# A change to a kernel

A Trainium2 kernel in Tile for eight cores. Each change is traced through the code before it is run; then its result is given, and at the end why.

## The inputs

From the reference program:

~~~python
kernel_name = 'mk_seq_postln_d1_jaxref_r4_12b041'
~~~

The reference program's inputs, by name, type and shape, before any split over the cores:

~~~text
L0_attn_x: bfloat16 [4, 1024, 512]
L0_attn_Wq: bfloat16 [512, 512]
L0_attn_Wk: bfloat16 [512, 32]
L0_attn_Wv: bfloat16 [512, 32]
L0_attn_Wo: bfloat16 [512, 512]
L0_attn_bo: bfloat16 [512]
L0_ffn_gate_w: bfloat16 [512, 1536]
L0_ffn_up_w: bfloat16 [512, 1536]
L0_ffn_down_w: bfloat16 [1536, 512]
L0_ffn_gate_scale: bfloat16 [1536]
L0_ffn_up_scale: bfloat16 [1536]
L0_ffn_down_scale: bfloat16 [512]
~~~

## The kernel

This version passes the check below.

~~~python
from contextlib import ExitStack
import numpy as np
import ml_dtypes
import concourse.bass as bass
import concourse.tile as tile
from concourse import mybir
BF = mybir.dt.bfloat16
F32 = mybir.dt.float32
U16 = mybir.dt.uint16
ALU = mybir.AluOpType
ACT = mybir.ActivationFunctionType
AX = mybir.AxisListType
BIG = -1.0e9
GROUPS = [list(range(8))]
def input_shard_spec():
    return {
        "L0_attn_x": (("core_a", "core_b"), None, None),
        "L0_ffn_gate_w": ("core_a", ("core_b", "hbm")),
        "L0_ffn_up_w": ("core_a", ("core_b", "hbm")),
        "L0_ffn_down_w": (("core_b", "hbm"), "core_a"),
        "L0_ffn_gate_scale": (("core_b", "hbm"),),
        "L0_ffn_up_scale": (("core_b", "hbm"),),
        "L0_ffn_down_scale": ("core_a",),
    }
def _bf(a):
    return np.ascontiguousarray(np.asarray(a, np.float32).astype(ml_dtypes.bfloat16))
def _tables():
    pos = np.arange(-128, 1024).astype(np.float32)
    inv = np.exp(-np.log(np.float32(10000.0)) * (np.arange(0, 16, 2).astype(np.float32) / 16))
    th = pos[None, :] * inv.astype(np.float32)[:, None]
    cos = np.ones((32, 1152), np.float32)
    sin = np.zeros((32, 1152), np.float32)
    cos[0:8] = np.cos(th)
    cos[8:16] = np.cos(th)
    sin[0:8] = -np.sin(th)
    sin[8:16] = np.sin(th)
    cs = np.stack([np.tile(cos, (4, 1)), np.tile(sin, (4, 1))], axis=1)
    swap = np.zeros((128, 128), np.float32)
    for p in range(128):
        d = p % 32
        q = p + 8 if d < 8 else (p - 8 if d < 16 else p)
        swap[q, p] = 1.0
    ident = np.eye(128, dtype=np.float32)
    r = np.arange(32)
    low = np.where(r[:, None] <= r[None, :], BIG, 0.0)
    high = np.where(r[:, None] > r[None, :], BIG, 0.0)
    strips = np.tile(np.concatenate([low.T, high.T], axis=1), (4, 1))
    win0 = np.zeros((2, 128, 160), np.float32)
    for h in range(2):
        for t in range(4):
            w = np.zeros((32, 160), np.float32)
            w[:, 0:32] = low.T
            w[:, 128:160] = high.T
            if h == 0:
                w[:, : 128 - 32 * t] = BIG
            win0[h, 32 * t:32 * t + 32] = w
    mcon = np.zeros((128, 16), np.float32)
    for t in range(4):
        for j in range(16):
            k = 16 * (t % 2) + j
            mcon[32 * t:32 * t + 32, j] = high[k] if t < 2 else low[k]
            if t == 0 and j == 0:
                mcon[0:32, 0] = BIG
    sel = np.zeros((128, 5, 128), np.float32)
    for t in range(4):
        sel[32 * t:32 * t + 16, t, :] = 1.0
        sel[32 * t:32 * t + 16, 4, 32 * t:32 * t + 32] = 1.0
        for k in range(1, 32):
            sel[32 * (k // 16) + 16 + k % 16, t, 96 + k] = 1.0
        for k in range(32):
            sel[64 + 32 * (k // 16) + 16 + k % 16, 4, 32 * t + k] = 1.0
    sel0 = np.stack([sel, sel])
    for t in range(4):
        for c in range(4):
            if c < 3 - t:
                sel0[0, 16, t, 32 * c:32 * c + 32] = 1.0
    sel0[0, 16, 4, :] = 1.0
    blk = np.zeros((128, 4), np.float32)
    for t in range(4):
        blk[32 * t:32 * t + 32, t] = 1.0
    first = np.concatenate([ident, swap, blk], axis=1)
    static = np.concatenate([strips, mcon, sel.reshape(128, -1)], axis=1)
    dyn = np.concatenate([win0, sel0.reshape(2, 128, -1)], axis=2)
    dyn = np.transpose(dyn, (1, 0, 2)).reshape(128, -1)
    return _bf(cs.reshape(128, -1)), _bf(first), _bf(static), _bf(dyn)
def kernel(tc, ins, outs):
    nc = tc.nc
    out = outs[0]
    x = ins["L0_attn_x"]
    cs_np, fi_np, st_np, dy_np = _tables()
    cs_d = nc.inline_tensor(cs_np, name="cs_tab")
    fi_d = nc.inline_tensor(fi_np, name="fi_tab")
    st_d = nc.inline_tensor(st_np, name="st_tab")
    dy_d = nc.inline_tensor(dy_np, name="dy_tab")
    NST = st_np.shape[1]
    NDY = dy_np.shape[1] // 2
    pid = nc.sync.partition_id()
    half = pid % 2
    with (
        tc.sbuf_pool(name="const", bufs=1) as cp,
        tc.sbuf_pool(name="work", bufs=2) as wp,
        tc.psum_pool(name="psS", bufs=3) as psS,
        tc.psum_pool(name="psA", bufs=2) as psA,
        tc.psum_pool(name="psF", bufs=2) as psF,
        tc.psum_pool(name="psY", bufs=1) as psY,
        ExitStack() as stack,
    ):
        nhalf = cp.tile([128, 1], F32, name="nhalf")
        nc.gpsimd.memset(nhalf[:], -0.5)
        warm = cp.tile([128, 1], F32, name="warm")
        nc.gpsimd.memset(warm[:], 1.0)
        warm2 = cp.tile([128, 1], F32, name="warm2")
        nc.gpsimd.tensor_tensor(warm2[:], warm[:], nhalf[:], op=ALU.pow)
        warm3 = cp.tile([128, 1], F32, name="warm3")
        nc.scalar.activation(warm3[:], warm[:], ACT.Exp)
        xs = cp.tile([128, 5, 512], BF, name="xs")
        x0 = x[0]
        fi = cp.tile([128, 260], BF, name="fi")
        nc.scalar.dma_start(out=fi[:], in_=fi_d[:, :])
        wraw = cp.tile([128, 2304], BF, name="wraw")
        nc.scalar.dma_start(out=wraw[:, 0:768].rearrange("p (c i) -> p c i", c=2),
                            in_=ins["L0_ffn_gate_w"].rearrange("(c p) i -> p c i", p=128))
        nc.scalar.dma_start(out=wraw[:, 768:1536].rearrange("p (c i) -> p c i", c=2),
                            in_=ins["L0_ffn_up_w"].rearrange("(c p) i -> p c i", p=128))
        scl = cp.tile([128, 1024], BF, name="scl")
        nc.scalar.dma_start(out=scl[:, 0:384], in_=ins["L0_ffn_gate_scale"][:].partition_broadcast(128))
        nc.scalar.dma_start(out=scl[:, 384:768], in_=ins["L0_ffn_up_scale"][:].partition_broadcast(128))
        nc.sync.dma_start(out=xs[:, 0, :], in_=x0[bass.ds(half * 384, 128), :])
        for k in range(2):
            nc.sync.dma_start(
                out=xs[:, 1 + 2 * k:3 + 2 * k, :],
                in_=x0[bass.ds(half * 512 + 256 * k, 256), :].rearrange("(n p) c -> p n c", p=128))
        wk = cp.tile([128, 4, 32], BF, name="wk")
        nc.sync.dma_start(out=wk[:], in_=ins["L0_attn_Wk"].rearrange("(c p) o -> p c o", p=128))
        wq = cp.tile([128, 4, 512], BF, name="wq")
        nc.sync.dma_start(out=wq[:], in_=ins["L0_attn_Wq"].rearrange("(c p) o -> p c o", p=128))
        cs = cp.tile([128, 2, 640], BF, name="cs")
        nc.sync.dma_start(out=cs[:], in_=cs_d[:, :].rearrange("p (a t) -> p a t", a=2)[:, :, bass.ds(half * 512, 640)])
        dy = cp.tile([128, NDY], BF, name="dy")
        nc.sync.dma_start(out=dy[:], in_=dy_d[:, bass.ds(half * NDY, NDY)])
        st = cp.tile([128, NST], BF, name="st")
        nc.sync.dma_start(out=st[:], in_=st_d[:, :])
        nc.sync.dma_start(out=wraw[:, 1536:2304].rearrange("p (c i) -> p c i", c=3),
                          in_=ins["L0_ffn_down_w"].rearrange("(c p) i -> p c i", p=128))
        nc.sync.dma_start(out=scl[:, 768:1024], in_=ins["L0_ffn_down_scale"][:].partition_broadcast(128))
        wv = cp.tile([128, 4, 32], BF, name="wv")
        nc.sync.dma_start(out=wv[:], in_=ins["L0_attn_Wv"].rearrange("(c p) o -> p c o", p=128))
        wo = cp.tile([128, 4, 512], BF, name="wo")
        nc.sync.dma_start(out=wo[:], in_=ins["L0_attn_Wo"].rearrange("(c p) o -> p c o", p=128))
        bo = cp.tile([128, 512], BF, name="bo")
        nc.sync.dma_start(out=bo[:], in_=ins["L0_attn_bo"][:].partition_broadcast(128))
        ident, swap, blkb = fi[:, 0:128], fi[:, 128:256], fi[:, 256:260]
        strips = st[:, 0:64].rearrange("p (a k) -> p a k", a=2)
        mcon = st[:, 64:80]
        sel = st[:, 80:720].rearrange("p (s k) -> p s k", s=5)
        win0 = dy[:, 0:160]
        sel0 = dy[:, 160:800].rearrange("p (s k) -> p s k", s=5)
        blk = cp.tile([128, 4], F32, name="blk")
        nc.vector.tensor_copy(blk[:], blkb)
        every = cp.tile([128, 4, 8, 512], BF, name="every")
        wgu = cp.tile([128, 8, 1536], BF, name="wgu")
        wdn = cp.tile([128, 8, 768], BF, name="wdn")
        cc = stack.enter_context(tc.collective(replica_groups=GROUPS, shared_outs=[wgu[:], wdn[:], every[:]], sems=6))
        xT = cp.tile([128, 4, 640], BF, name="xT")
        def xpose(n):
            pt = psA.tile([128, 4, 128], BF, name="pt", tag="A")
            for c in range(4):
                nc.tensor.transpose(pt[:, c, :], xs[:, n, c * 128:(c + 1) * 128], ident)
            (nc.vector.tensor_copy if n % 2 else nc.scalar.copy)(xT[:, :, n * 128:(n + 1) * 128], pt[:])
        def rope(dst, src_ps, cosv, sinv, shape):
            n = int(np.prod(shape))
            v = (lambda a: a) if len(shape) == 1 else (lambda a: a.rearrange("p (g t) -> p g t", g=shape[0]))
            raw = wp.tile([128, n], BF, name=f"raw{n}")
            nc.scalar.copy(raw[:], src_ps)
            rp = psY.tile([128, 512], F32, name="rp", tag="Y")
            nc.tensor.matmul(rp[:, 0:n], lhsT=swap, rhs=raw[:], start=True, stop=True)
            t1 = wp.tile([128, n], BF, name=f"t1{n}")
            nc.vector.tensor_tensor(v(t1[:]), v(raw[:]), cosv, op=ALU.mult)
            t2 = wp.tile([128, n], BF, name=f"t2{n}")
            nc.vector.tensor_tensor(v(t2[:]), v(rp[:, 0:n]), sinv, op=ALU.mult)
            nc.vector.tensor_tensor(dst, v(t1[:]), v(t2[:]), op=ALU.add)
        wk4 = cp.tile([128, 4, 4, 32], BF, name="wk4")
        kT = cp.tile([128, 640], BF, name="kT")
        kTz = cp.tile([128, 4, 640], BF, name="kTz")
        qT = cp.tile([128, 4, 4, 128], BF, name="qT")
        va = cp.tile([128, 17, 33], BF, name="va")
        vb = cp.tile([128, 4, 4, 33], BF, name="vb")
        def kproj(a, n):
            kp = psF.tile([128, 512], F32, name="kp", tag="F")
            for c in range(4):
                nc.tensor.matmul(kp[:, 0:n], lhsT=wk4[:, c].rearrange("p a b -> p (a b)"),
                                 rhs=xT[:, c, a:a + n], start=(c == 0), stop=(c == 3))
            rope(kT[:, a:a + n], kp[:, 0:n], cs[:, 0, a:a + n], cs[:, 1, a:a + n], (n,))
            for h in range(4):
                nc.scalar.activation(kTz[:, h, a:a + n], kT[:, a:a + n], ACT.Copy, scale=blk[:, h:h + 1])
        def qproj(b):
            qp = psF.tile([128, 4, 128], F32, name="qp", tag="F")
            s = slice(128 + 128 * b, 256 + 128 * b)
            for g in range(4):
                for c in range(4):
                    nc.tensor.matmul(qp[:, g, :], lhsT=wq[:, c, g * 128:(g + 1) * 128], rhs=xT[:, c, s],
                                     start=(c == 0), stop=(c == 3), skip_group_check=True)
            bc = lambda a: a.unsqueeze(1).to_broadcast([128, 4, 128])
            rope(qT[:, b], qp[:].rearrange("p g t -> p (g t)"), bc(cs[:, 0, s]), bc(cs[:, 1, s]), (4, 128))
        def vproj(w0, w1):
            vp = psF.tile([128, 9, 32], F32, name="vp", tag="F")
            for w in range(w0, w1):
                for c in range(4):
                    nc.tensor.matmul(vp[:, w - w0, :], lhsT=xT[:, c, 32 * w:32 * w + 128], rhs=wv[:, c, :],
                                     start=(c == 0), stop=(c == 3), skip_group_check=True)
            nc.scalar.copy(va[:, w0:w1, 0:32], vp[:, 0:w1 - w0, :])
        wexp = cp.tile([128, 2304], BF, name="wexp")
        wsum = cp.tile([128, 2304], F32, name="wsum")
        wmag = cp.tile([128, 2304], BF, name="wmag")
        wrnd = cp.tile([128, 2304], BF, name="wrnd")
        wmine = cp.tile([128, 2304], BF, name="wmine")
        def quantize(a, n):
            s = slice(a, a + n)
            nc.vector.tensor_scalar(wexp[:, s].bitcast(U16), wraw[:, s].bitcast(U16), 0x7F80, None, op0=ALU.bitwise_and)
            nc.vector.tensor_scalar(wmag[:, s], wexp[:, s], 2.0 ** -6, 1.5 * 2.0 ** 20, op0=ALU.max, op1=ALU.mult)
            nc.gpsimd.tensor_tensor(wsum[:, s], wraw[:, s], wmag[:, s], op=ALU.add)
            nc.gpsimd.tensor_tensor(wrnd[:, s], wsum[:, s], wmag[:, s], op=ALU.subtract)
        def scale(a, n, sc, c, eng):
            v = lambda t: t[:, a:a + n].rearrange("p (c i) -> p c i", c=c)
            eng.tensor_tensor(v(wmine), v(wrnd), sc.unsqueeze(1).to_broadcast([128, c, n // c]), op=ALU.mult)
        def send_weights(k):
            a, n, dst = ((0, 1536, wgu), (1536, 768, wdn))[k]
            i = cc.remote_dma_broadcast_einops(dst[:], wmine[:, a:a + n], remote_sem=cc.sems[k], repeat="R p f -> S p R f")
            cc.wait_inc(cc.sems[k], i, acquire=[dst[:]])
        nc.vector.tensor_copy(wk4[:], wk[:].unsqueeze(2).to_broadcast([128, 4, 4, 32]))
        xpose(0)
        xpose(1)
        quantize(0, 768)
        quantize(768, 768)
        kproj(0, 256)
        qproj(0)
        for n in range(2, 5):
            xpose(n)
        nc.vector.tensor_scalar(scl[:, 384:768], scl[:, 384:768], 0.5, None, op0=ALU.mult)
        scale(0, 768, scl[:, 0:384], 2, nc.vector)
        scale(768, 768, scl[:, 384:768], 2, nc.vector)
        send_weights(0)
        quantize(1536, 768)
        scale(1536, 768, scl[:, 768:1024], 3, nc.gpsimd)
        send_weights(1)
        mpads = []
        for i in range(2):
            mp = cp.tile([128, 16, 32], BF, name=f"mp{i}")
            nc.gpsimd.memset(mp[:, :, 0:16], 0.0)
            nc.gpsimd.tensor_copy(mp[:, :, 16:32], mcon.unsqueeze(1).to_broadcast([128, 16, 16]))
            mpads.append(mp)
        xb = cp.tile([128, 4, 512], BF, name="xb")
        wgv = wgu[:].rearrange("p s (m c i) -> p s m c i", m=2, c=2)
        wdv = wdn[:].rearrange("p s (c i) -> p s c i", c=3)
        OT = cp.tile([128, 4, 4, 128], BF, name="OT")
        x1T = cp.tile([128, 4, 512], BF, name="x1T")
        x1 = cp.tile([128, 4, 512], BF, name="x1")
        hT = cp.tile([128, 12, 512], BF, name="hT")
        Ds = {}
        def attn_max(b):
            mp = mpads[b % 2]
            mpf = mp[:].rearrange("p h s -> p (h s)")
            for i0 in range(0, 16, 3):
                nh = min(3, 16 - i0)
                S = psS.tile([128, 512], F32, name="S", tag="S")
                Sv = S[:, 0:160 * nh].rearrange("p (h k) -> p h k", h=nh)
                if b == 0:
                    nc.tensor.matmul(Sv, lhsT=ident, rhs=win0.unsqueeze(1).to_broadcast([128, nh, 160]),
                                     start=True, stop=False, skip_group_check=True)
                else:
                    nc.tensor.matmul(
                        S[:, 0:160 * nh].rearrange("p (h a k) -> p h a k", h=nh, k=32)[:, :, 0:5:4, :], lhsT=ident,
                        rhs=strips.unsqueeze(1).to_broadcast([128, nh, 2, 32]),
                        start=True, stop=False, skip_group_check=True)
                for i in range(i0, i0 + nh):
                    g, h = i // 4, i % 4
                    for t in range(4):
                        w0 = 128 * b + 32 * t
                        nc.tensor.matmul(Sv[32 * t:32 * t + 32, i - i0, :], lhsT=qT[:, b, g, 32 * t:32 * t + 32],
                                         rhs=kTz[:, h, w0:w0 + 160], start=False, stop=(i == i0 + nh - 1),
                                         tile_position=(0, 32 * t), skip_group_check=True)
                nc.vector.tensor_reduce(mpf[:, 33 * i0:33 * (i0 + nh - 1) + 1:33], Sv, axis=AX.X, op=ALU.max, negate=True)
            D = wp.tile([128, 16, 32], BF, name="D")
            nc.vector.transpose(D[:].rearrange("p h q -> p (h q)"), mpf)
            Ds[b] = D
        def attn_out(b):
            Df = Ds[b][:].rearrange("p h q -> p (h q)")
            pm = wp.tile([128, 5, 512], BF, name="pm")
            sl = sel0 if b == 0 else sel
            for u in (4, 0, 1, 2, 3):
                T = psS.tile([128, 512], F32, name="T", tag="S")
                Tv = T[:].rearrange("p (g h q) -> p g h q", g=4, h=4)
                nc.tensor.matmul(T[:], lhsT=sl[:, u, :], rhs=Df, start=True, stop=False, skip_group_check=True)
                for h in range(4):
                    if u < 4:
                        w0 = 128 * b + 32 * u
                        nc.tensor.matmul(Tv[:, :, h, :], lhsT=kTz[:, h, w0 + 32:w0 + 160],
                                         rhs=qT[:, b, :, 32 * u:32 * u + 32], start=False, stop=(h == 3),
                                         skip_group_check=True)
                    else:
                        for t in range(4):
                            w0 = 128 * b + 32 * t
                            nc.tensor.matmul(Tv[32 * t:32 * t + 32, :, h, :], lhsT=kTz[:, h, w0:w0 + 32],
                                             rhs=qT[:, b, :, 32 * t:32 * t + 32], start=False, stop=(h == 3),
                                             tile_position=(0, 32 * t), skip_group_check=True)
                nc.scalar.activation(pm[:, u, :], T[:], ACT.Exp, scale=32.0 ** -0.5)
            for tp in range(2):
                ov = psA.tile([128, 8, 33], F32, name="ov", tag="A")
                for t2 in range(2):
                    t = 2 * tp + t2
                    for g in range(4):
                        nc.tensor.matmul(ov[:, 4 * t2 + g, :], lhsT=pm[:, t, 128 * g:128 * g + 128],
                                         rhs=va[:, 4 * b + t + 1, :], start=True, stop=False, skip_group_check=True)
                        nc.tensor.matmul(ov[:, 4 * t2 + g, :], lhsT=pm[:, 4, 128 * g:128 * g + 128],
                                         rhs=vb[:, b, t, :], start=False, stop=True, skip_group_check=True)
                rz = wp.tile([128, 8, 1], F32, name="rz")
                nc.vector.reciprocal(rz[:], ov[:, :, 32:33])
                on = wp.tile([128, 4, 2, 32], BF, name="on")
                nc.vector.tensor_tensor(on[:].rearrange("p g t d -> p t g d"),
                                        ov[:, :, 0:32].rearrange("p (t g) d -> p t g d", t=2),
                                        rz[:].rearrange("p (t g) o -> p t g o", t=2).to_broadcast([128, 2, 4, 32]),
                                        op=ALU.mult)
                nc.vector.transpose(OT[:, b, :, 64 * tp:64 * tp + 64], on[:].rearrange("p g t d -> p g (t d)"))
        def layernorm(src_ps, dst, on_act):
            stt = wp.tile([128, 6], F32, name="stt")
            nc.vector.bn_stats(stt[:], src_ps)
            mv = wp.tile([128, 2], F32, name="mv")
            nc.vector.bn_aggr(mv[:], stt[:])
            ve = wp.tile([128, 1], F32, name="ve")
            nc.gpsimd.tensor_scalar(ve[:], mv[:, 1:2], 1e-5, None, op0=ALU.add)
            rs = wp.tile([128, 1], F32, name="rs")
            nc.gpsimd.tensor_tensor(rs[:], ve[:], nhalf[:], op=ALU.pow)
            if on_act:
                nb = wp.tile([128, 1], F32, name="nb")
                nc.gpsimd.tensor_scalar(nb[:], mv[:, 0:1], rs[:], -1.0, op0=ALU.mult, op1=ALU.mult)
                nc.scalar.activation(dst, src_ps, ACT.Identity, bias=nb[:], scale=rs[:])
            else:
                nc.vector.tensor_scalar(dst, src_ps, mv[:, 0:1], rs[:], op0=ALU.subtract, op1=ALU.mult)
        def outproj(b):
            yp = psA.tile([128, 512], F32, name="yp", tag="A")
            nc.tensor.matmul(yp[:], lhsT=ident, rhs=xb[:, b, :], start=True, stop=False)
            for g in range(4):
                nc.tensor.matmul(yp[:], lhsT=OT[:, b, g, :], rhs=wo[:, g, :],
                                 start=False, stop=(g == 3))
            layernorm(yp[:], x1[:, b, :], True)
            pt = psA.tile([128, 4, 128], BF, name="pt2", tag="A")
            for c in range(4):
                nc.tensor.transpose(pt[:, c, :], x1[:, b, c * 128:(c + 1) * 128], ident)
            nc.scalar.copy(x1T[:, :, b * 128:(b + 1) * 128], pt[:])
        def ffn(b):
            N = slice(128 * b, 128 * b + 128)
            for ip in range(6):
                fp = psF.tile([128, 2, 2, 128], F32, name="fp", tag="F")
                for m in range(2):
                    for i2 in range(2):
                        it = 2 * ip + i2
                        for c in range(4):
                            s = (c // 2) * 4 + it // 3
                            i0 = (it % 3) * 128
                            nc.tensor.matmul(fp[:, m, i2, :], lhsT=wgv[:, s, m, c % 2, i0:i0 + 128], rhs=x1T[:, c, N],
                                             start=(c == 0), stop=(c == 3), skip_group_check=True)
                th = wp.tile([128, 2, 128], F32, name="th")
                nc.scalar.activation(th[:], fp[:, 0], ACT.Tanh, scale=0.5)
                uu = wp.tile([128, 2, 128], BF, name="uu")
                nc.scalar.copy(uu[:], fp[:, 1])
                gg = wp.tile([128, 2, 128], BF, name="gg")
                nc.vector.scalar_tensor_tensor(gg[:], th[:], 1.0, fp[:, 0], op0=ALU.add, op1=ALU.mult)
                nc.vector.tensor_tensor(hT[:, 2 * ip:2 * ip + 2, N], gg[:], uu[:], op=ALU.mult)
            yp = psY.tile([128, 512], F32, name="y2p", tag="Y")
            for it in range(12):
                nc.tensor.matmul(yp[:].rearrange("p (a o) -> p a o", a=2), lhsT=hT[:, it, N],
                                 rhs=wdv[:, it // 3::4, it % 3, :],
                                 start=(it == 0), stop=(it == 11))
                if it == 7:
                    nc.tensor.matmul(yp[:], lhsT=ident, rhs=x1[:, b, :], start=False, stop=False)
            ob = wp.tile([128, 512], BF, name="ob")
            layernorm(yp[:], ob[:], False)
            i = cc.remote_dma_broadcast_einops(every[:, b], ob[:], remote_sem=cc.sems[2 + b], repeat="R p f -> S p R f")
            cc.wait_inc(cc.sems[2 + b], i, acquire=[every[:, b]])
            (nc.sync if b % 2 else nc.scalar).dma_start(
                out=out[:, :, :].rearrange("n s f -> (n s) f").rearrange("(r b p) f -> b p r f", r=8, b=4)[b], in_=every[:, b])
        nc.gpsimd.memset(va[:, :, 32:33], 1.0)
        attn_max(0)
        kproj(256, 384)
        qproj(1)
        vproj(0, 9)
        for t in range(4):
            nc.vector.tensor_scalar(vb[:, 0:2, t, :], va[:, 0:8:4, :], blk[:, t:t + 1], None, op0=ALU.mult)
        attn_max(1)
        for b in range(4):
            nc.gpsimd.tensor_tensor(xb[:, b, :], xs[:, 1 + b, :], bo[:], op=ALU.add)
        attn_out(0)
        outproj(0)
        qproj(2)
        vproj(9, 17)
        for t in range(4):
            nc.vector.tensor_scalar(vb[:, 2:4, t, :], va[:, 8:16:4, :], blk[:, t:t + 1], None, op0=ALU.mult)
        qproj(3)
        attn_max(2)
        attn_out(1)
        outproj(1)
        attn_max(3)
        attn_out(2)
        outproj(2)
        attn_out(3)
        outproj(3)
        for b in range(4):
            ffn(b)
~~~

## The check

Each version is built for the chip and then run in the instruction-level simulator with its race detector on. The run must end, and the outputs must be finite and agree with the reference within bounds. A version can fail by a data race, a semaphore race, a deadlock, NaN or inf, wrong values, a read of memory that it has not written, or a refusal by the build. The simulator fills memory that was never written with NaN and refuses most reads of bytes that still belong to an earlier tile. Tile gives a tile its slot at its first write; tiles of one tag take their slots in the order in which the code first writes them, while other ready work may be reordered; a deadlock over slots is found when the kernel is built.

## Change 1, to the kernel above

~~~diff
--- before.py
+++ after.py
@@ -54,45 +54,20 @@
             if h == 0:
                 w[:, : 128 - 32 * t] = BIG
             win0[h, 32 * t:32 * t + 32] = w
-    mcon = np.zeros((128, 16), np.float32)
-    for t in range(4):
-        for j in range(16):
-            k = 16 * (t % 2) + j
-            mcon[32 * t:32 * t + 32, j] = high[k] if t < 2 else low[k]
-            if t == 0 and j == 0:
-                mcon[0:32, 0] = BIG
-    sel = np.zeros((128, 5, 128), np.float32)
-    for t in range(4):
-        sel[32 * t:32 * t + 16, t, :] = 1.0
-        sel[32 * t:32 * t + 16, 4, 32 * t:32 * t + 32] = 1.0
-        for k in range(1, 32):
-            sel[32 * (k // 16) + 16 + k % 16, t, 96 + k] = 1.0
-        for k in range(32):
-            sel[64 + 32 * (k // 16) + 16 + k % 16, 4, 32 * t + k] = 1.0
-    sel0 = np.stack([sel, sel])
-    for t in range(4):
-        for c in range(4):
-            if c < 3 - t:
-                sel0[0, 16, t, 32 * c:32 * c + 32] = 1.0
-    sel0[0, 16, 4, :] = 1.0
     blk = np.zeros((128, 4), np.float32)
     for t in range(4):
         blk[32 * t:32 * t + 32, t] = 1.0
-    first = np.concatenate([ident, swap, blk], axis=1)
-    static = np.concatenate([strips, mcon, sel.reshape(128, -1)], axis=1)
-    dyn = np.concatenate([win0, sel0.reshape(2, 128, -1)], axis=2)
-    dyn = np.transpose(dyn, (1, 0, 2)).reshape(128, -1)
-    return _bf(cs.reshape(128, -1)), _bf(first), _bf(static), _bf(dyn)
+    first = np.concatenate([ident, swap, blk, strips], axis=1)
+    dyn = np.transpose(win0, (1, 0, 2)).reshape(128, -1)
+    return _bf(cs.reshape(128, -1)), _bf(first), _bf(dyn)
 def kernel(tc, ins, outs):
     nc = tc.nc
     out = outs[0]
     x = ins["L0_attn_x"]
-    cs_np, fi_np, st_np, dy_np = _tables()
+    cs_np, fi_np, dy_np = _tables()
     cs_d = nc.inline_tensor(cs_np, name="cs_tab")
     fi_d = nc.inline_tensor(fi_np, name="fi_tab")
-    st_d = nc.inline_tensor(st_np, name="st_tab")
     dy_d = nc.inline_tensor(dy_np, name="dy_tab")
-    NST = st_np.shape[1]
     NDY = dy_np.shape[1] // 2
     pid = nc.sync.partition_id()
     half = pid % 2
@@ -113,9 +88,14 @@
         nc.gpsimd.tensor_tensor(warm2[:], warm[:], nhalf[:], op=ALU.pow)
         warm3 = cp.tile([128, 1], F32, name="warm3")
         nc.scalar.activation(warm3[:], warm[:], ACT.Exp)
+        zero = cp.tile([128, 512], BF, name="zero")
+        nc.vector.memset(zero[:], 0.0)
+        zp = psY.tile([128, 512], F32, name="zp", tag="Y")
+        for i in range(9):
+            nc.tensor.matmul(zp[:], lhsT=zero[:, 0:128], rhs=zero[:], start=True, stop=True)
         xs = cp.tile([128, 5, 512], BF, name="xs")
         x0 = x[0]
-        fi = cp.tile([128, 260], BF, name="fi")
+        fi = cp.tile([128, 324], BF, name="fi")
         nc.scalar.dma_start(out=fi[:], in_=fi_d[:, :])
         wraw = cp.tile([128, 2304], BF, name="wraw")
         nc.scalar.dma_start(out=wraw[:, 0:768].rearrange("p (c i) -> p c i", c=2),
@@ -138,8 +118,6 @@
         nc.sync.dma_start(out=cs[:], in_=cs_d[:, :].rearrange("p (a t) -> p a t", a=2)[:, :, bass.ds(half * 512, 640)])
         dy = cp.tile([128, NDY], BF, name="dy")
         nc.sync.dma_start(out=dy[:], in_=dy_d[:, bass.ds(half * NDY, NDY)])
-        st = cp.tile([128, NST], BF, name="st")
-        nc.sync.dma_start(out=st[:], in_=st_d[:, :])
         nc.sync.dma_start(out=wraw[:, 1536:2304].rearrange("p (c i) -> p c i", c=3),
                           in_=ins["L0_ffn_down_w"].rearrange("(c p) i -> p c i", p=128))
         nc.sync.dma_start(out=scl[:, 768:1024], in_=ins["L0_ffn_down_scale"][:].partition_broadcast(128))
@@ -150,11 +128,8 @@
         bo = cp.tile([128, 512], BF, name="bo")
         nc.sync.dma_start(out=bo[:], in_=ins["L0_attn_bo"][:].partition_broadcast(128))
         ident, swap, blkb = fi[:, 0:128], fi[:, 128:256], fi[:, 256:260]
-        strips = st[:, 0:64].rearrange("p (a k) -> p a k", a=2)
-        mcon = st[:, 64:80]
-        sel = st[:, 80:720].rearrange("p (s k) -> p s k", s=5)
-        win0 = dy[:, 0:160]
-        sel0 = dy[:, 160:800].rearrange("p (s k) -> p s k", s=5)
+        strips = fi[:, 260:324].rearrange("p (a k) -> p a k", a=2)
+        win0 = dy[:]
         blk = cp.tile([128, 4], F32, name="blk")
         nc.vector.tensor_copy(blk[:], blkb)
         every = cp.tile([128, 4, 8, 512], BF, name="every")
@@ -167,11 +142,11 @@
             for c in range(4):
                 nc.tensor.transpose(pt[:, c, :], xs[:, n, c * 128:(c + 1) * 128], ident)
             (nc.vector.tensor_copy if n % 2 else nc.scalar.copy)(xT[:, :, n * 128:(n + 1) * 128], pt[:])
-        def rope(dst, src_ps, cosv, sinv, shape):
+        def rope(dst, src_ps, cosv, sinv, shape, scale):
             n = int(np.prod(shape))
             v = (lambda a: a) if len(shape) == 1 else (lambda a: a.rearrange("p (g t) -> p g t", g=shape[0]))
             raw = wp.tile([128, n], BF, name=f"raw{n}")
-            nc.scalar.copy(raw[:], src_ps)
+            nc.scalar.activation(raw[:], src_ps, ACT.Copy, scale=scale)
             rp = psY.tile([128, 512], F32, name="rp", tag="Y")
             nc.tensor.matmul(rp[:, 0:n], lhsT=swap, rhs=raw[:], start=True, stop=True)
             t1 = wp.tile([128, n], BF, name=f"t1{n}")
@@ -190,7 +165,7 @@
             for c in range(4):
                 nc.tensor.matmul(kp[:, 0:n], lhsT=wk4[:, c].rearrange("p a b -> p (a b)"),
                                  rhs=xT[:, c, a:a + n], start=(c == 0), stop=(c == 3))
-            rope(kT[:, a:a + n], kp[:, 0:n], cs[:, 0, a:a + n], cs[:, 1, a:a + n], (n,))
+            rope(kT[:, a:a + n], kp[:, 0:n], cs[:, 0, a:a + n], cs[:, 1, a:a + n], (n,), 1.0)
             for h in range(4):
                 nc.scalar.activation(kTz[:, h, a:a + n], kT[:, a:a + n], ACT.Copy, scale=blk[:, h:h + 1])
         def qproj(b):
@@ -201,7 +176,7 @@
                     nc.tensor.matmul(qp[:, g, :], lhsT=wq[:, c, g * 128:(g + 1) * 128], rhs=xT[:, c, s],
                                      start=(c == 0), stop=(c == 3), skip_group_check=True)
             bc = lambda a: a.unsqueeze(1).to_broadcast([128, 4, 128])
-            rope(qT[:, b], qp[:].rearrange("p g t -> p (g t)"), bc(cs[:, 0, s]), bc(cs[:, 1, s]), (4, 128))
+            rope(qT[:, b], qp[:].rearrange("p g t -> p (g t)"), bc(cs[:, 0, s]), bc(cs[:, 1, s]), (4, 128), 32.0 ** -0.5)
         def vproj(w0, w1):
             vp = psF.tile([128, 9, 32], F32, name="vp", tag="F")
             for w in range(w0, w1):
@@ -243,12 +218,6 @@
         quantize(1536, 768)
         scale(1536, 768, scl[:, 768:1024], 3, nc.gpsimd)
         send_weights(1)
-        mpads = []
-        for i in range(2):
-            mp = cp.tile([128, 16, 32], BF, name=f"mp{i}")
-            nc.gpsimd.memset(mp[:, :, 0:16], 0.0)
-            nc.gpsimd.tensor_copy(mp[:, :, 16:32], mcon.unsqueeze(1).to_broadcast([128, 16, 16]))
-            mpads.append(mp)
         xb = cp.tile([128, 4, 512], BF, name="xb")
         wgv = wgu[:].rearrange("p s (m c i) -> p s m c i", m=2, c=2)
         wdv = wdn[:].rearrange("p s (c i) -> p s c i", c=3)
@@ -256,22 +225,24 @@
         x1T = cp.tile([128, 4, 512], BF, name="x1T")
         x1 = cp.tile([128, 4, 512], BF, name="x1")
         hT = cp.tile([128, 12, 512], BF, name="hT")
-        Ds = {}
-        def attn_max(b):
-            mp = mpads[b % 2]
-            mpf = mp[:].rearrange("p h s -> p (h s)")
-            for i0 in range(0, 16, 3):
-                nh = min(3, 16 - i0)
+        Ps = {}
+        UNITS = ((0, 3), (3, 3), (6, 3), (9, 3), (12, 2), (14, 2))
+        def attn_scores(b):
+            nm = wp.tile([128, 16], F32, name="nm")
+            P = wp.tile([128, 16, 160], BF, name="P")
+            for i0, nh in UNITS:
                 S = psS.tile([128, 512], F32, name="S", tag="S")
                 Sv = S[:, 0:160 * nh].rearrange("p (h k) -> p h k", h=nh)
-                if b == 0:
-                    nc.tensor.matmul(Sv, lhsT=ident, rhs=win0.unsqueeze(1).to_broadcast([128, nh, 160]),
-                                     start=True, stop=False, skip_group_check=True)
-                else:
-                    nc.tensor.matmul(
-                        S[:, 0:160 * nh].rearrange("p (h a k) -> p h a k", h=nh, k=32)[:, :, 0:5:4, :], lhsT=ident,
-                        rhs=strips.unsqueeze(1).to_broadcast([128, nh, 2, 32]),
-                        start=True, stop=False, skip_group_check=True)
+                for t in range(4):
+                    r = slice(32 * t, 32 * t + 32)
+                    if b == 0:
+                        nc.tensor.matmul(Sv[r], lhsT=ident[:, r], rhs=win0.unsqueeze(1).to_broadcast([128, nh, 160]),
+                                         start=True, stop=False, tile_position=(0, 32 * t), skip_group_check=True)
+                    else:
+                        nc.tensor.matmul(
+                            S[r, 0:160 * nh].rearrange("p (h a k) -> p h a k", h=nh, k=32)[:, :, 0:5:4, :],
+                            lhsT=ident[:, r], rhs=strips.unsqueeze(1).to_broadcast([128, nh, 2, 32]),
+                            start=True, stop=False, tile_position=(0, 32 * t), skip_group_check=True)
                 for i in range(i0, i0 + nh):
                     g, h = i // 4, i % 4
                     for t in range(4):
@@ -279,39 +250,29 @@
                         nc.tensor.matmul(Sv[32 * t:32 * t + 32, i - i0, :], lhsT=qT[:, b, g, 32 * t:32 * t + 32],
                                          rhs=kTz[:, h, w0:w0 + 160], start=False, stop=(i == i0 + nh - 1),
                                          tile_position=(0, 32 * t), skip_group_check=True)
-                nc.vector.tensor_reduce(mpf[:, 33 * i0:33 * (i0 + nh - 1) + 1:33], Sv, axis=AX.X, op=ALU.max, negate=True)
-            D = wp.tile([128, 16, 32], BF, name="D")
-            nc.vector.transpose(D[:].rearrange("p h q -> p (h q)"), mpf)
-            Ds[b] = D
+                nc.vector.tensor_reduce(nm[:, i0:i0 + nh], Sv, axis=AX.X, op=ALU.max, negate=True)
+                for i in range(i0, i0 + nh):
+                    nc.scalar.activation(P[:, i, :], Sv[:, i - i0, :], ACT.Exp, bias=nm[:, i:i + 1])
+            Ps[b] = P
         def attn_out(b):
-            Df = Ds[b][:].rearrange("p h q -> p (h q)")
-            pm = wp.tile([128, 5, 512], BF, name="pm")
-            sl = sel0 if b == 0 else sel
-            for u in (4, 0, 1, 2, 3):
-                T = psS.tile([128, 512], F32, name="T", tag="S")
-                Tv = T[:].rearrange("p (g h q) -> p g h q", g=4, h=4)
-                nc.tensor.matmul(T[:], lhsT=sl[:, u, :], rhs=Df, start=True, stop=False, skip_group_check=True)
-                for h in range(4):
-                    if u < 4:
-                        w0 = 128 * b + 32 * u
-                        nc.tensor.matmul(Tv[:, :, h, :], lhsT=kTz[:, h, w0 + 32:w0 + 160],
-                                         rhs=qT[:, b, :, 32 * u:32 * u + 32], start=False, stop=(h == 3),
-                                         skip_group_check=True)
-                    else:
-                        for t in range(4):
-                            w0 = 128 * b + 32 * t
-                            nc.tensor.matmul(Tv[32 * t:32 * t + 32, :, h, :], lhsT=kTz[:, h, w0:w0 + 32],
-                                             rhs=qT[:, b, :, 32 * t:32 * t + 32], start=False, stop=(h == 3),
-                                             tile_position=(0, 32 * t), skip_group_check=True)
-                nc.scalar.activation(pm[:, u, :], T[:], ACT.Exp, scale=32.0 ** -0.5)
+            P = Ps[b]
+            pm = wp.tile([128, 4, 16, 32], BF, name="pm")
+            pl = wp.tile([128, 16, 32], BF, name="pl")
+            for i0, nh in UNITS:
+                pt = psA.tile([128, 3, 128], BF, name="ptp", tag="A")
+                for i in range(i0, i0 + nh):
+                    nc.tensor.transpose(pt[:, i - i0, :], P[:, i, 32:160], ident)
+                nc.scalar.copy(pm[:, :, i0:i0 + nh, :].rearrange("p t h q -> p h t q"),
+                               pt[:, 0:nh, :].rearrange("p h (t q) -> p h t q", t=4))
+            nc.vector.transpose(pl[:], P[:, :, 0:32])
             for tp in range(2):
                 ov = psA.tile([128, 8, 33], F32, name="ov", tag="A")
                 for t2 in range(2):
                     t = 2 * tp + t2
                     for g in range(4):
-                        nc.tensor.matmul(ov[:, 4 * t2 + g, :], lhsT=pm[:, t, 128 * g:128 * g + 128],
+                        nc.tensor.matmul(ov[:, 4 * t2 + g, :], lhsT=pm[:, t, 4 * g:4 * g + 4, :].rearrange("p h q -> p (h q)"),
                                          rhs=va[:, 4 * b + t + 1, :], start=True, stop=False, skip_group_check=True)
-                        nc.tensor.matmul(ov[:, 4 * t2 + g, :], lhsT=pm[:, 4, 128 * g:128 * g + 128],
+                        nc.tensor.matmul(ov[:, 4 * t2 + g, :], lhsT=pl[:, 4 * g:4 * g + 4, :].rearrange("p h q -> p (h q)"),
                                          rhs=vb[:, b, t, :], start=False, stop=True, skip_group_check=True)
                 rz = wp.tile([128, 8, 1], F32, name="rz")
                 nc.vector.reciprocal(rz[:], ov[:, :, 32:33])
@@ -380,13 +341,13 @@
             (nc.sync if b % 2 else nc.scalar).dma_start(
                 out=out[:, :, :].rearrange("n s f -> (n s) f").rearrange("(r b p) f -> b p r f", r=8, b=4)[b], in_=every[:, b])
         nc.gpsimd.memset(va[:, :, 32:33], 1.0)
-        attn_max(0)
+        attn_scores(0)
         kproj(256, 384)
         qproj(1)
         vproj(0, 9)
         for t in range(4):
             nc.vector.tensor_scalar(vb[:, 0:2, t, :], va[:, 0:8:4, :], blk[:, t:t + 1], None, op0=ALU.mult)
-        attn_max(1)
+        attn_scores(1)
         for b in range(4):
             nc.gpsimd.tensor_tensor(xb[:, b, :], xs[:, 1 + b, :], bo[:], op=ALU.add)
         attn_out(0)
@@ -396,10 +357,10 @@
         for t in range(4):
             nc.vector.tensor_scalar(vb[:, 2:4, t, :], va[:, 8:16:4, :], blk[:, t:t + 1], None, op0=ALU.mult)
         qproj(3)
-        attn_max(2)
+        attn_scores(2)
         attn_out(1)
         outproj(1)
-        attn_max(3)
+        attn_scores(3)
         attn_out(2)
         outproj(2)
         attn_out(3)
~~~

### Trace

1. The hunks in order.
   - `_tables`: `mcon`, `sel` and `sel0` go. `strips` moves into `first` (128+128+4+64 = 324 columns). `dyn` is `win0` alone, [128, 320].
   - Table load: `st_d`, `NST` and tile `st` go. NDY is 160.
   - Warm-up: new SBUF tile `zero`, new PSUM tile `zp` (tag Y, bufs=1), nine matmuls.
   - Views: `fi` is [128, 324], `strips = fi[:, 260:324]`, `win0 = dy[:]`.
   - `rope`: a `scale` argument, 1.0 for K and 32**-0.5 for Q.
   - `mpads` go.
   - `attn_max` becomes `attn_scores`: new `nm` and `P` (work pool, two slots each), S in tag S, start matmuls per quadrant, Exp from S into P.
   - `attn_out`: `pm` is now [128,4,16,32], new `pl`, new `ptp` in tag A, and transposes in place of the score recomputation.
   - Calls are renamed, in the same order.

2. Tables. `fi_d[:, :]` is [128, 324] into a tile of the same shape. `blkb` is columns 256:260 and `strips` is 260:324, 64 wide, split a=2, k=32. `dy` receives columns `half*160` to `half*160+160`; row p of `dyn` holds `win0[0,p]` and then `win0[1,p]`, so the core's half is selected. No use of `sel`, `sel0`, `mcon` or `st` remains, and `low` and `high` still precede their uses. This place closes.

3. Warm-up. `nc.vector.memset(zero[:], 0.0)` writes every byte that the matmuls read. `zp` is 512 fp32, one bank, and each matmul has `start=True`. Does `zp` hold the single Y slot against `rp`? Its last access is the ninth matmul, which waits only for the memset, so the slot then frees. The next Y writer is also TensorE, and the Trainium skill's PSUM page states that matmuls start and complete in program order. PSUM pools total 3+2+2+1 = 8 banks, as before.

4. Scale. `raw` is the scaled projection, and both `t1` and `t2` derive from it, so the rotation is linear in the scale. Q carries 32**-0.5 once and Exp carries no further scale. The parameter named `scale` hides the outer function only inside `rope`, which never calls that function.

5. Scores, first trip b=0, i0=0, nh=3. S uses columns 0:480 of one bank. For t=0, `ident[:, 0:32]` selects rows 0..31 of `win0` into partitions 0..31 with `start=True`; t=1..3 do the same for their quadrants. Can one start clear another's bits? The PSUM page gives the zero region as bank times the quadrants written, so the four are independent. Every score matmul follows with `start=False` in its own quadrant and adds.
   Middle trip, b=1: the start writes only a=0 and a=4 of each head (columns 0:32 and 128:160). Columns 32:128 have clear bits, so their first score matmul overwrites while the strip columns add. Last unit (14,2) uses 320 columns. The units cover 3·4+2+2 = 16 heads.
   All positions are (0, 32t), with K=128, so these are column tiles of one row tile. The ban on concurrent row tiles in a bank is not met.

6. Does ScalarE read S beside VectorE? `tensor_reduce` writes `nm[:, i0:i0+nh]`, and each Exp takes `bias=nm[:, i:i+1]` from those columns, so each Exp follows its reduce by data. The S slot is reused only after those Exps. Because `negate=True`, the largest exponent is 0. For half 0, b=0, t=0, `high.T` leaves key 128+q unmasked for k≤q, so at least one key survives per row. Masked terms become exp of about -1e9, which is 0. No inf or NaN arises here.

7. Output layout. `P[:, i, 32:160]` is [128 queries, 128 keys] bf16. Its transpose into `pt[:, i-i0, :]` gives keys on partitions and columns (t q). The copy stores it as `pm[key, t, i, q]`. For t, partition kk is key 128b+32t+32+kk, which is exactly window `4*b+t+1` of `va`. Columns `4g:4g+4` flatten to (h q), as the old code had.
   The 32×32 VectorE transpose gives `pl[32t+k, i, q] = P[32t+q, i, k]`. `vb[:, b, t]` keeps only partitions of block t, and those hold keys 128b+32t+k, so the other blocks multiply by zero. The sum column comes from the same `P`. Values agree.
   Transposed rows are 128 bf16, an even count at a 4-byte start, so the page's paired-write warning is satisfied. For nh=2 the copy reads `0:nh` only.

8. Slots. The order is scores 0, scores 1, out 0, scores 2, out 1, scores 3, out 2, out 3. `P` for b=2 reuses the slot of b=0 after out 0, and b=3 after out 1. Each out reads its `P` last in `pl` and the transposes. Tag A has two slots; every `ptp` dies at its copy before a third is wanted. No cycle is found.

9. Space. Does the work pool still fit? First, tags: in the passing code `mp0` and `mp1` came from a pool with bufs=1, were assigned to one variable, and were both used later. They could not have shared one slot, so the explicit name separates tags. Hence `raw256`, `raw384` and `raw512` each count, and likewise `t1` and `t2`.
   Tiles are padded to 32 B per partition. Constants: small [128,1] tiles 128, `zero` 1024, `xs` 5120, `fi` 672, `wraw` 4608, `scl` 2048, `wk` 256, `wq` 4096, `cs` 2560, `dy` 320, `wv` 256, `wo` 4096, `bo` 1024, `blk` 32: 26240. `every` 32768, `wgu` 24576, `wdn` 12288: 95872. `xT` 5120, `wk4` 1024, `kT` 1280, `kTz` 5120, `qT` 4096, `va` 1152, `vb` 1056: 114720. The five weight scratch tiles, 4·4608+9216 = 27648: 142368. `xb`, `OT`, `x1T`, `x1` 16384 and `hT` 12288: 171040.

10. Work pool, one slot each: the nine rope tiles 6912, `nm` 64, `P` 5120, `pm` 4096, `pl` 1024, `rz` 32, `on` 512, the five layernorm tiles 160, `th` 1024, `uu` 512, `gg` 512, `ob` 1024: 20992. Two slots give 41984. Total 171040+41984 = 213024 bytes.
    The Trainium skill's SBUF page gives 224 KiB less a 16 KiB scratch, 208 KiB = 212992 bytes. The total is 32 bytes over. The former kernel is 4704 bytes lower, 208320, and fits. Unpadded, the new total would be about 212610 and would fit, so the finding rests on padding and on two slots being reserved for every tag, including those with one tile. The page's figure is also marked approximate.

11. Weighing. Steps 2 to 8 leave the dataflow sound; its riskiest new access is Exp reading S after the reduce, closed by `bias=nm[:, i:i+1]`. The one fault is space, met at build before anything runs: `P` in two slots takes the padded total just past the limit. The forecast is a refusal by the build for lack of SBUF, with a large remaining chance of a pass because the margin is 32 bytes.

Verdict before the run: the build refuses it (chance of passing: 46 in 100).

### Result

The version was refused by the build.

~~~text
ValueError: Not enough space for pool "work" with 41 kb per partition, max_allocated=0 in MemoryType.SB. There was 40.8125 kb per partition left
Pool allocated at kernel.py:91
~~~

## Trying a fix

Step 10 found this fault. Pool "work" asks 41 kb, exactly its 41984 bytes; 40.8125 kb is 41792, so the shortage is 192 bytes, not 32. A repair must free that much; `zero` repeats one value, so broadcasting 128 columns frees 768 and keeps all nine full-width warm-up matmuls.

~~~diff
--- before.py
+++ after.py
@@ -89,9 +89,10 @@
         warm3 = cp.tile([128, 1], F32, name="warm3")
         nc.scalar.activation(warm3[:], warm[:], ACT.Exp)
-        zero = cp.tile([128, 512], BF, name="zero")
+        zero = cp.tile([128, 128], BF, name="zero")
         nc.vector.memset(zero[:], 0.0)
-        zp = psY.tile([128, 512], F32, name="zp", tag="Y")
+        zp = psY.tile([128, 4, 128], F32, name="zp", tag="Y")
         for i in range(9):
-            nc.tensor.matmul(zp[:], lhsT=zero[:, 0:128], rhs=zero[:], start=True, stop=True)
+            nc.tensor.matmul(zp[:], lhsT=zero[:], rhs=zero[:].unsqueeze(1).to_broadcast([128, 4, 128]),
+                             start=True, stop=True)
         xs = cp.tile([128, 5, 512], BF, name="xs")
         x0 = x[0]
~~~

Shrinking `zero` from 1024 to 256 bytes leaves 42560 bytes for the 41984 of "work", a margin of 576. `zp` stays one bank, and its broadcast operand has the form that the `win0` matmul already uses. The new risk is small; the larger one is a fault that the build had not reached, such as the strided VectorE transpose into `pl` or the bias-carrying Exp. The dataflow traced sound, so a pass is likely. Chance of passing: 85 in 100.

The patched version passed the check.

The run confirms that the patched total fits and that the broadcast warm-up operand builds. It also shows no second fault behind the first in the simulator; the patched version was not run on a chip. The patch cures the shortage by shrinking one tile, gives up none of the change and adds no order. Moving `pl`, which `attn_out` allocates once per block, to a pool with one slot would free 1024 bytes, but each block's transpose into it would then wait for the previous block's `ov` matmuls.

## Why change 1 failed

In this kernel every tag of the pool `work`, which has `bufs=2`, reserves two padded slots, whether or not two of its tiles are ever live together. The rule comes from the code and the Tile rules; the limit comes from the message. Before the change these lines had 4512 bytes to spare. The pool `work` grew by 8320 bytes and the constants gave back 3616, a net growth of 4704.

On a chip. The build refuses this version, so no program exists and nothing reaches a chip.

The trace in hindsight. Step 10 decided the case, and its work total is exact. One number is false: steps 10 and 11 say "32 bytes over" and "the margin is 32 bytes", but the true shortage is 192. The const sum of 171040 recounts correctly, so a further 160 bytes of the 212992 were not available, for a reason that the printed lines do not show.

The former total of 208320 also recounts correctly. The refusal settles the doubt whether padding and two slots are reserved for every tag. Steps 2 to 8 name no fault, and the passing run of the patched version supports them in the simulator.

To carry over. When a change adds tiles to an SBUF pool with `bufs=2`, add up the largest tile of every tag in bytes, padded to 32 and doubled where the tag has two slots, against what the other pools leave. The usable limit can lie slightly below the SBUF page's approximate 208 KiB, here by 160 bytes, so a total that close to it is settled only by the build.
